# A change to a kernel

A Trainium2 kernel in Tile for eight cores. Each change is traced through the code before it is run; then its result is given, and at the end why.

## The inputs

From the reference program:

~~~python
kernel_name = 'mk_seq_preln_d1_jaxref_r8_46ca5b'
~~~

The reference program's inputs, by name, type and shape, before any split over the cores:

~~~text
L0_attn_x: bfloat16 [8, 512, 128]
L0_attn_Wk: bfloat16 [128, 128]
L0_attn_bk: bfloat16 [128]
L0_attn_Wv: bfloat16 [128, 512]
L0_attn_bv: bfloat16 [512]
L0_attn_Wf: bfloat16 [512, 128]
L0_attn_bf: bfloat16 [128]
L0_ffn_w_q: bfloat16 [128, 512]
L0_ffn_w_k: bfloat16 [128, 512]
L0_ffn_w_gate: bfloat16 [128, 64]
L0_ffn_value_experts: bfloat16 [8, 8, 128, 64]
L0_ffn_output_experts: bfloat16 [8, 8, 64, 128]
~~~

## The kernel

This version passes the check below.

~~~python
from concourse import mybir
F32 = mybir.dt.float32
BF = mybir.dt.bfloat16
HF = mybir.dt.float16
ALU = mybir.AluOpType
ACT = mybir.ActivationFunctionType
AX = mybir.AxisListType
def input_shard_spec():
    return {"L0_attn_x": (("core_a", "core_b", "hbm"), None, None)}
def kernel(tc, ins, outs):
    nc = tc.nc
    out = outs[0]
    x_d = ins["L0_attn_x"]
    NT = 4
    gdram = [nc.dram_tensor(f"gate_rows{t}", [64, 128], BF) for t in range(NT)]
    from contextlib import ExitStack
    with ExitStack() as es:
        cst = es.enter_context(tc.sbuf_pool(name="cst", bufs=1))
        per = es.enter_context(tc.sbuf_pool(name="per", bufs=1))
        gp = es.enter_context(tc.sbuf_pool(name="gp", bufs=2))
        g1p = es.enter_context(tc.sbuf_pool(name="g1p", bufs=1))
        wk = es.enter_context(tc.sbuf_pool(name="wk", bufs=2))
        pp = es.enter_context(tc.sbuf_pool(name="pp", bufs=6))
        ps_sc = es.enter_context(tc.psum_pool(name="ps_sc", bufs=2))
        ps_one = es.enter_context(tc.psum_pool(name="ps_one", bufs=1))
        ps_py = es.enter_context(tc.psum_pool(name="ps_py", bufs=4))
        xb = cst.tile([128, NT, 128], BF, name="xb")
        nc.sync.dma_start(out=xb[:, 0, :], in_=x_d[0, 0:128, :])
        nc.sync.dma_start(out=xb[:, 1:NT, :], in_=x_d[0, 128:512, :].rearrange("(t p) d -> p t d", p=128))
        Wk = cst.tile([128, 128], BF, name="Wk")
        nc.scalar.dma_start(out=Wk[:], in_=ins["L0_attn_Wk"][:, :])
        Wv = cst.tile([128, 512], BF, name="Wv")
        nc.sync.dma_start(out=Wv[:], in_=ins["L0_attn_Wv"][:, :])
        bias = cst.tile([128, 768], BF, name="bias")
        nc.vector.memset(bias[:], 0.0)
        nc.scalar.dma_start(out=bias[0:1, 0:128], in_=ins["L0_attn_bk"][:].unsqueeze(0))
        nc.scalar.dma_start(out=bias[0:1, 128:640], in_=ins["L0_attn_bv"][:].unsqueeze(0))
        nc.scalar.dma_start(out=bias[0:1, 640:768], in_=ins["L0_attn_bf"][:].unsqueeze(0))
        e0 = cst.tile([128, 128], BF, name="e0")
        nc.vector.memset(e0[:], 0.0)
        nc.vector.memset(e0[0:1, :], 1.0)
        Wf = cst.tile([128, 4, 128], BF, name="Wf")
        nc.sync.dma_start(out=Wf[:], in_=ins["L0_attn_Wf"][:, :].rearrange("(c p) d -> p c d", p=128))
        Wf32 = cst.tile([128, 4, 128], F32, name="Wf32")
        Wg = cst.tile([128, 64], BF, name="Wg")
        nc.sync.dma_start(out=Wg[:], in_=ins["L0_ffn_w_gate"][:, :])
        Wq2 = cst.tile([128, 512], BF, name="Wq2")
        nc.sync.dma_start(out=Wq2[:], in_=ins["L0_ffn_w_q"][:, :])
        Wk2 = cst.tile([128, 512], BF, name="Wk2")
        nc.sync.dma_start(out=Wk2[:], in_=ins["L0_ffn_w_k"][:, :])
        VE = cst.tile([128, 8, 8, 64], BF, name="VE")
        for e in range(8):
            nc.sync.dma_start(out=VE[:, :, e, :], in_=ins["L0_ffn_value_experts"][e, :, :, :].rearrange("h d k -> d h k"))
        OE = cst.tile([128, 4, 8, 128], BF, name="OE")
        for h in range(8):
            nc.sync.dma_start(
                out=OE[64 * (h % 2) : 64 * (h % 2) + 64, h // 2, :, :],
                in_=ins["L0_ffn_output_experts"][:, h, :, :].rearrange("e k d -> k e d"),
            )
        ones_f = cst.tile([128, 128], F32, name="ones_f")
        nc.vector.memset(ones_f[:], 1.0)
        id_f = cst.tile([128, 128], F32, name="id_f")
        nc.gpsimd.affine_select(
            out=id_f[:], in_=ones_f[:], pattern=[[-1, 128]], compare_op=ALU.is_equal, fill=0.0, base=0, channel_multiplier=1
        )
        id_h = cst.tile([128, 128], HF, name="id_h")
        nc.vector.tensor_copy(id_h[:], id_f[:])
        id_b = cst.tile([128, 128], BF, name="id_b")
        nc.vector.tensor_copy(id_b[:], id_f[:])
        neg4 = cst.tile([128, 4, 128], BF, name="neg4")
        nc.vector.memset(neg4[:].rearrange("p a q -> p (a q)"), 0.0)
        nc.gpsimd.affine_select(
            out=neg4[:], in_=neg4[:], pattern=[[0, 4], [1, 128]], compare_op=ALU.is_ge, fill=-1e30, base=0, channel_multiplier=-1
        )
        mhalf = cst.tile([128, NT], F32, name="mhalf")
        nc.vector.memset(mhalf[:], -0.5)
        QM = [per.tile([128, 4, 4, 128], HF, name=f"QM{t}") for t in range(NT)]
        qM2 = [per.tile([128, 4, 2, 128], BF, name=f"qM2_{t}") for t in range(NT)]
        nc.vector.memset(QM[0][:].rearrange("p s j q -> p (s j q)").bitcast(F32), 0.0)
        KT = per.tile([128, NT, 4, 128], HF, name='KT')
        Qx = [per.tile([128, 16, 4, 8], HF, name=f"Qx{t}") for t in range(NT)]
        Kx = [per.tile([128, 16, 4, 8], HF, name=f"Kx{t}") for t in range(NT)]
        Vh = [per.tile([128, 16, 33], BF, name=f"Vh{t}") for t in range(NT)]
        Vl = [per.tile([128, 16, 32], BF, name=f"Vl{t}") for t in range(NT)]
        V2 = [per.tile([128, 8, 65], BF, name=f"V2_{t}") for t in range(NT)]
        def zero_pads(t):
            if t > 0:
                nc.gpsimd.memset(QM[t][:].rearrange("p s j q -> p (s j q)").bitcast(F32), 0.0)
            nc.gpsimd.memset(qM2[t][:].rearrange("p c j q -> p (c j q)").bitcast(F32), 0.0)
        def pads(t):
            nc.gpsimd.memset(Qx[t][:, :, 3, :], 0.0)
            nc.gpsimd.memset(Kx[t][:, :, 3, :], 0.0)
            nc.gpsimd.memset(Vh[t][:, :, 32:33], 1.0)
            nc.gpsimd.memset(V2[t][:, :, 64:65], 1.0)
        pads(0)
        kT2 = [per.tile([128, 4, 128], BF, name=f"kT2_{t}") for t in range(NT)]
        x2T_ = [per.tile([128, 2, 128], HF, name=f"x2T{t}") for t in range(NT)]
        gm_ = [per.tile([128, 8, 8], BF, name=f"gm{t}") for t in range(NT)]
        gmB = [None] * NT
        gmX = [[] for _ in range(NT)]
        xx1 = [per.tile([128, 128], F32, name=f"xx1_{t}") for t in range(NT)]
        xn = [per.tile([128, 128], F32, name=f"xn{t}") for t in range(NT)]
        own = [per.tile([128, 128], BF, name=f"own{t}") for t in range(NT)]
        every = [per.tile([128, 8, 128], BF, name=f"every{t}") for t in range(NT)]
        def rstd_of(var, n, tag):
            ve = wk.tile([128, n], F32, name=f"ve_{tag}", tag=f"ve_{tag}")
            nc.vector.tensor_scalar(ve[:], var, 1e-5, None, op0=ALU.add)
            r = wk.tile([128, n], F32, name=f"r_{tag}", tag=f"r_{tag}")
            nc.gpsimd.tensor_tensor(r[:], ve[:], mhalf[:, 0:n], op=ALU.pow)
            return r
        mv1 = per.tile([128, NT, 2], F32, name="mv1")
        def ln1(ts):
            for t in ts:
                st = wk.tile([128, 6], F32, name="st", tag="st")
                nc.vector.bn_stats(st[:], xb[:, t, :])
                nc.vector.bn_aggr(mv1[:, t, :], st[:])
            return rstd_of(mv1[:, ts[0] : ts[-1] + 1, 1], len(ts), f"ln1{ts[0]}")
        def prologue(t, r1):
            x1 = wk.tile([128, 128], F32, name="x1", tag="x1")
            nc.vector.tensor_scalar(x1[:], xb[:, t, :], mv1[:, t, 0:1], r1, op0=ALU.subtract, op1=ALU.mult)
            nc.gpsimd.tensor_tensor(xx1[t][:], x1[:], xb[:, t, :], op=ALU.add)
            qx = Qx[t][:]
            xs = wk.tile([128, 2, 128], HF, name="xs", tag="xs")
            nc.vector.tensor_copy(xs[:, 0, :], x1[:])
            nc.vector.tensor_tensor(xs[:, 1, :], x1[:], xs[:, 0, :], op=ALU.subtract)
            xhv = xs[:, 0, :].rearrange("p (h d) -> p h d", d=8)
            cp = nc.vector.tensor_copy if t == 0 else nc.gpsimd.tensor_copy
            cp(qx[:, :, 0:2, :], xhv.unsqueeze(2).to_broadcast([128, 16, 2, 8]))
            cp(qx[:, :, 2, :], xs[:, 1, :].rearrange("p (h d) -> p h d", d=8))
            yield
            pt = ps_py.tile([128, 2, 128], HF, name="pt", tag="py")
            nc.tensor.transpose(pt[:, 0, :], xs[:, 0, :], id_h[:])
            nc.tensor.transpose(pt[:, 1, :], xs[:, 1, :], id_h[:])
            x1T = wk.tile([128, 2, 128], HF, name="x1T", tag="x1T")
            nc.scalar.copy(x1T[:], pt[:])
            yield
            qs = qx.rearrange("p (s j) a d -> p s (j a d)", s=4)
            pq = ps_py.tile([128, 4, 128], HF, name="pq", tag="py")
            for s in range(4):
                nc.tensor.transpose(pq[:, s, :], qs[:, s, :], id_h[:])
            if t < 2:
                for j in range(4):
                    (nc.scalar.copy if j % 2 else nc.vector.tensor_copy)(QM[t][32 * j : 32 * j + 32, :, j, :], pq[32 * j : 32 * j + 32, :, :])
            else:
                QT = wk.tile([128, 4, 128], HF, name="QT", tag="QT")
                nc.scalar.copy(QT[:], pq[:])
                for j in range(4):
                    nc.sync.dma_start(out=QM[t][32 * j : 32 * j + 32, :, j, :], in_=QT[32 * j : 32 * j + 32, :, :])
            yield
            pk = ps_py.tile([128, 128], F32, name="pk", tag="py")
            nc.tensor.matmul(pk[:], x1T[:, 0, :], Wk[:], start=True, stop=False)
            nc.tensor.matmul(pk[:], x1T[:, 1, :], Wk[:], start=False, stop=False)
            nc.tensor.matmul(pk[:], e0[:], bias[:, 0:128], start=False, stop=True)
            kx = Kx[t][:]
            pkv = pk[:].rearrange("p (h d) -> p h d", d=8)
            nc.vector.tensor_copy(kx[:, :, 0:4:2, :], pkv.unsqueeze(2).to_broadcast([128, 16, 2, 8]))
            nc.vector.tensor_tensor(kx[:, :, 1, :], pkv, kx[:, :, 0, :], op=ALU.subtract)
            yield
            pv = ps_py.tile([128, 512], F32, name="pv", tag="py")
            nc.tensor.matmul(pv[:], x1T[:, 0, :], Wv[:], start=True, stop=False)
            nc.tensor.matmul(pv[:], x1T[:, 1, :], Wv[:], start=False, stop=False)
            nc.tensor.matmul(pv[:], e0[:], bias[:, 128:640], start=False, stop=True)
            pvv = pv[:].rearrange("p (h d) -> p h d", d=32)
            nc.scalar.copy(Vh[t][:, :, 0:32], pvv)
            nc.vector.tensor_tensor(Vl[t][:], pvv, Vh[t][:, :, 0:32], op=ALU.subtract)
            yield
            ks = kx.rearrange("p (s j) a d -> p s (j a d)", s=4)
            pk2 = ps_py.tile([128, 4, 128], HF, name="pk2", tag="py")
            for s in range(4):
                nc.tensor.transpose(pk2[:, s, :], ks[:, s, :], id_h[:])
            nc.vector.tensor_copy(KT[:, t, :, :], pk2[:])
            yield
        cnt = [0]
        def attn1_units(t):
            kbs = [t] + list(range(t))
            out_ = []
            for u in range(2):
                st = {}
                for i, kb in enumerate(kbs):
                    for ss in range(2):
                        out_.append((t, u, st, kb, 2 * u + ss, ss, i == 0 and ss == 0, i == len(kbs) - 1, i == len(kbs) - 1 and ss == 1))
            return out_
        P = {}
        def sc_exp(n, unit):
            t, u, st, kb, s_, ss, first, lastkb, fin = unit
            sc = ps_sc.tile([128, 4, 128], F32, name="sc", tag="sc")
            nc.tensor.matmul(sc[:], KT[:, kb, s_, :], QM[t][:, s_, :, :], start=True, stop=kb != t)
            if kb == t:
                nc.tensor.matmul(sc[:], id_b[:], neg4[:], start=False, stop=True)
            p = pp.tile([128, 4, 128], F32, name="p", tag="p")
            nc.scalar.activation(p[:], sc[:], ACT.Exp)
            hi = p[:].bitcast(BF).rearrange("p h (q two) -> p h q two", two=2)[:, :, :, 1]
            lo = pp.tile([128, 4, 128], BF, name="lo", tag="lo")
            eng = nc.gpsimd if n % 5 in (1, 3) else nc.vector
            eng.tensor_tensor(lo[:], p[:], hi, op=ALU.subtract)
            P[n] = (hi, lo)
        def pv_unit(n, unit):
            t, u, st, kb, s_, ss, first, lastkb, fin = unit
            hi, lo = P.pop(n)
            if first:
                st["acc"] = ps_one.tile([128, 8, 33], F32, name="acc", tag="acc1")
            acc = st["acc"]
            for j in range(4):
                h = 4 * s_ + j
                a = 4 * ss + j
                nc.tensor.matmul(acc[:, a, :], hi[:, j, :], Vh[kb][:, h, :], start=first and j == 0, stop=False, skip_group_check=True)
                nc.tensor.matmul(acc[:, a, 0:32], hi[:, j, :], Vl[kb][:, h, :], start=False, stop=False, skip_group_check=True)
            for j in range(4):
                h = 4 * s_ + j
                a = 4 * ss + j
                nc.tensor.matmul(acc[:, a, :], lo[:, j, :], Vh[kb][:, h, :], start=False, stop=lastkb, skip_group_check=True)
            if fin:
                rs = wk.tile([128, 8], F32, name="rs", tag="rs")
                nc.vector.reciprocal(rs[:], acc[:, :, 32])
                nc.vector.tensor_tensor(
                    o1[:, t, 8 * u : 8 * u + 8, :], acc[:, :, 0:32], rs[:].unsqueeze(2).to_broadcast([128, 8, 32]), op=ALU.mult
                )
        def gelu(o1, n):
            g = g1p.tile([128, n, 4, 128], F32, name="g", tag=f"g{n}")
            nc.scalar.activation(g[:].rearrange("p t c n -> p (t c n)"), o1.rearrange("p t h d -> p (t h d)"), ACT.Gelu)
            return g
        def post1(t, g):
            pg = ps_py.tile([128, 4, 128], F32, name="pg", tag="py")
            for c in range(4):
                nc.tensor.transpose(pg[:, c, :], g[:, c, :], id_f[:])
            gT = wk.tile([128, 4, 128], F32, name="gT", tag="gT")
            nc.scalar.copy(gT[:], pg[:])
            yield
            pw = ps_py.tile([128, 128], F32, name="pw", tag="py")
            nc.tensor.matmul(pw[:], e0[:], bias[:, 640:768], start=True, stop=False)
            for c in range(4):
                nc.tensor.matmul(pw[:], gT[:, c, :], Wf32[:, c, :], start=False, stop=c == 3)
            nc.vector.tensor_tensor(xn[t][:], pw[:], xx1[t][:], op=ALU.add)
            yield
        def gates(t):
            st = wk.tile([128, 6], F32, name="st2", tag="st")
            nc.vector.bn_stats(st[:], xn[t][:])
            mv = wk.tile([128, 2], F32, name="mv2", tag="mv2")
            nc.vector.bn_aggr(mv[:], st[:])
            r = rstd_of(mv[:, 1:2], 1, "ln2")
            x2 = wk.tile([128, 128], F32, name="x2", tag="x2")
            nc.vector.tensor_scalar(x2[:], xn[t][:], mv[:, 0:1], r[:], op0=ALU.subtract, op1=ALU.mult)
            x2s = wk.tile([128, 2, 128], HF, name="x2s", tag="x2s")
            nc.vector.tensor_copy(x2s[:, 0, :], x2[:])
            nc.vector.tensor_tensor(x2s[:, 1, :], x2[:], x2s[:, 0, :], op=ALU.subtract)
            yield
            yield
            pt = ps_py.tile([128, 2, 128], HF, name="pt2", tag="py")
            nc.tensor.transpose(pt[:, 0, :], x2s[:, 0, :], id_h[:])
            nc.tensor.transpose(pt[:, 1, :], x2s[:, 1, :], id_h[:])
            x2T = x2T_[t]
            nc.vector.tensor_copy(x2T[:], pt[:])
            yield
            pl = ps_py.tile([128, 8, 8], F32, name="pl", tag="py")
            plf = pl[:].rearrange("p h e -> p (h e)")
            nc.tensor.matmul(plf, x2T[:, 0, :], Wg[:], start=True, stop=False)
            nc.tensor.matmul(plf, x2T[:, 1, :], Wg[:], start=False, stop=True)
            lmax = wk.tile([128, 8], F32, name="lmax", tag="lmax")
            nc.vector.tensor_reduce(lmax[:], pl[:], axis=AX.X, op=ALU.max)
            oh = wk.tile([128, 8, 8], F32, name="oh", tag="oh")
            nc.vector.tensor_tensor(oh[:], pl[:], lmax[:].unsqueeze(2).to_broadcast([128, 8, 8]), op=ALU.is_equal)
            th = wk.tile([128, 8], F32, name="th", tag="th")
            nc.scalar.activation(th[:], lmax[:], ACT.Tanh, scale=0.5)
            gt = wk.tile([128, 8], F32, name="gt", tag="gt")
            nc.vector.tensor_scalar(gt[:], th[:], 0.5, 0.5, op0=ALU.mult, op1=ALU.add)
            gm = gm_[t]
            nc.vector.tensor_tensor(gm[:], oh[:], gt[:].unsqueeze(2).to_broadcast([128, 8, 8]), op=ALU.mult)
            yield
            yield
            pgm = ps_py.tile([64, 128], BF, name="pgm", tag="py")
            nc.tensor.transpose(pgm[:], gm[:].rearrange("p h e -> p (h e)"), id_b[:])
            gmT = wk.tile([64, 128], BF, name="gmT", tag="gmT")
            nc.vector.tensor_copy(gmT[:], pgm[:])
            nc.sync.dma_start(out=gdram[t][:, :], in_=gmT[:])
            gmB[t] = gp.tile([128, 4, 8, 128], BF, name=f"gmB{t}", tag="gmB")
            for h2 in range(2):
                src = gdram[t][:, :].rearrange("(hp two e) n -> two hp (e n)", two=2, e=8)[h2, :, :]
                nc.sync.dma_start(
                    out=gmB[t][64 * h2 : 64 * h2 + 64, :, :, :].rearrange("p hp e n -> p hp (e n)"), in_=src.partition_broadcast(64)
                )
            yield
        def values(t):
            x2T = x2T_[t]
            for W in (Wq2, Wk2):
                pq = ps_py.tile([128, 4, 128], F32, name="pq2", tag="py")
                for c in range(4):
                    nc.tensor.matmul(pq[:, c, :], W[:, 128 * c : 128 * c + 128], x2T[:, 0, :], start=True, stop=True)
                if W is Wk2:
                    nc.scalar.copy(kT2[t][:], pq[:])
                else:
                    nc.scalar.copy(qM2[t][0:64, :, 0, :], pq[0:64, :, :])
                    nc.vector.tensor_copy(qM2[t][64:128, :, 1, :], pq[64:128, :, :])
                yield
            gmv = lambda h: gm_[t][:, h, :].unsqueeze(1).to_broadcast([128, 64, 8])
            va = None
            G = [None, None]
            for i in range(11):
                if i < 8:
                    h = i
                    if h % 4 == 0:
                        G[h // 4] = wk.tile([128, 4, 64, 8], BF, name="G", tag="G")
                    py = ps_py.tile([128, 64, 8], F32, name="py", tag="py")
                    nc.tensor.matmul(py[:], x2T[:, 0, :], VE[:, h, :, :].rearrange("p e k -> p k e"), start=True, stop=True)
                    Gh = G[h // 4][:, h % 4, :, :]
                    if h in (2, 3, 6):
                        nc.vector.tensor_tensor(Gh, py[:], gmv(h), op=ALU.mult)
                    else:
                        Y = wk.tile([128, 64, 8], BF, name="Y", tag="Y")
                        nc.scalar.copy(Y[:], py[:])
                        (nc.gpsimd if h in (0, 4) else nc.vector).tensor_tensor(Gh, Y[:], gmv(h), op=ALU.mult)
                if i in (6, 10):
                    hg = i // 8
                    if va is None:
                        va = ps_py.tile([128, 8, 64], F32, name="va", tag="py")
                    for e in range(8):
                        nc.tensor.matmul(
                            va[:, 4 * hg : 4 * hg + 4, :], id_b[:], G[hg][:, :, :, e], start=hg == 0 and e == 0, stop=e == 7, skip_group_check=True
                        )
                yield
            nc.scalar.copy(V2[t][:, :, 0:64], va[:])
            yield
        def attn2(t):
            units = [(u, kb) for u in range(2) for kb in range(t + 1)]
            ps = {}
            acc = None
            L = 2
            for n in range(len(units) + L):
                if n < len(units):
                    u, kb = units[n]
                    sc = ps_sc.tile([128, 4, 128], F32, name="sc2", tag="sc")
                    for c_ in range(2):
                        c = 2 * u + c_
                        nc.tensor.matmul(sc[:, 2 * c_ : 2 * c_ + 2, :], kT2[kb][:, c, :], qM2[t][:, c, :, :], start=c_ == 0, stop=True, skip_group_check=True)
                    p = pp.tile([128, 4, 128], BF, name="p2", tag="p2")
                    nc.scalar.activation(p[:], sc[:], ACT.Exp, scale=0.125)
                    if kb == t:
                        nc.gpsimd.affine_select(
                            out=p[:], in_=p[:], pattern=[[0, 4], [1, 128]], compare_op=ALU.is_ge, fill=0.0, base=0, channel_multiplier=-1
                        )
                    ps[n] = p
                if n >= L:
                    u, kb = units[n - L]
                    p = ps.pop(n - L)
                    if kb == 0:
                        acc = ps_one.tile([128, 4, 65], F32, name="acc2", tag="acc2")
                    for c in range(4):
                        nc.tensor.matmul(
                            acc[:, c, :], p[:, c, :], V2[kb][:, 4 * u + c, :], start=kb == 0 and c == 0, stop=kb == t, skip_group_check=True
                        )
                    if kb == t:
                        rs = wk.tile([128, 4], F32, name="rs2", tag="rs2")
                        nc.vector.reciprocal(rs[:], acc[:, :, 64])
                        nc.vector.tensor_tensor(
                            o2[t][:, 4 * u : 4 * u + 4, :], acc[:, :, 0:64], rs[:].unsqueeze(2).to_broadcast([128, 4, 64]), op=ALU.mult
                        )
                yield
        def out2(t):
            pf = ps_py.tile([128, 128], F32, name="pf", tag="py")
            po = ps_py.tile([128, 4, 128], BF, name="po", tag="py")
            for hp in range(4):
                nc.tensor.transpose(po[:, hp, :], o2[t][:, 2 * hp : 2 * hp + 2, :].rearrange("p a k -> p (a k)"), id_b[:])
            yield
            for hp in range(4):
                og = wk.tile([128, 8, 128], BF, name="og", tag="og")
                nc.vector.tensor_tensor(
                    og[:], po[:, hp, :].unsqueeze(1).to_broadcast([128, 8, 128]), gmB[t][:, hp, :, :], op=ALU.mult
                )
                for e in range(8):
                    nc.tensor.matmul(pf[:], og[:, e, :], OE[:, hp, e, :], start=hp == 0 and e == 0, stop=hp == 3 and e == 7)
                yield
            nc.vector.tensor_tensor(own[t][:], pf[:], xn[t][:], op=ALU.add)
            send(t)
            yield
        def send(t):
            with tc.collective(replica_groups=[list(range(8))], shared_outs=[every[t][:]], sems=1) as cc:
                (recv,) = cc.sems
                cc.remote_dma_broadcast_einops(every[t][:], own[t][:], remote_sem=recv, repeat="R p f -> S p R f")
                cc.wait_inc(recv, 16, acquire=[every[t][:]])
            nc.sync.dma_start(out=out[:, 128 * t : 128 * t + 128, :].rearrange("r p d -> p r d"), in_=every[t][:])
        o1 = per.tile([128, NT, 16, 32], F32, name="o1")
        o2 = [per.tile([128, 8, 64], BF, name=f"o2_{t}") for t in range(NT)]
        units = [x for t in range(NT) for x in attn1_units(t)]
        L = 3
        def zip_(*gens):
            gens = list(gens)
            while gens:
                for g in list(gens):
                    try:
                        next(g)
                        yield
                    except StopIteration:
                        gens.remove(g)
        def seq(*gens):
            for g in gens:
                yield from g
        def pre(t):
            pads(t)
            zero_pads(t)
            yield from prologue(t, state["rb"][:, t - 1 : t])
        def pg_(ts):
            g = gelu(o1[:, ts[0] : ts[-1] + 1, :, :], len(ts))
            for _ in range(3):
                yield
            yield from zip_(*[seq(post1(t, g[:, i, :, :]), gates(t)) for i, t in enumerate(ts)])
        state = {}
        def stage2():
            yield from values(0)
            for t in range(NT):
                a = seq(attn2(t), out2(t))
                if t < NT - 1:
                    yield from zip_(a, values(t + 1))
                else:
                    yield from a
        def fills():
            yield 0
            state["W"] = nc.gpsimd.tensor_copy(Wf32[:], Wf[:])
            for _ in pre(2):
                yield 0
            for _ in pre(3):
                yield 0
            yield 15
            for _ in pg_([0, 1]):
                yield 15
            for _ in values(0):
                yield 19
            yield 27
            for _ in pg_([2]):
                yield 27
        with tc.manual_schedule(engines={mybir.EngineType.PE}):
            ra = ln1([0])
            p0 = prologue(0, ra[:, 0:1])
            next(p0)
            state["rb"] = ln1([1, 2, 3])
            for _ in zip_(p0, pre(1)):
                pass
            zero_pads(0)
            f = fills()
            f2 = stage2()
            nxt = next(f)
            for n in range(len(units) + L):
                if n < len(units):
                    sc_exp(n, units[n])
                if nxt is not None and n >= nxt:
                    nxt = next(f, None)
                if n >= L:
                    pv_unit(n - L, units[n - L])
            while nxt is not None:
                nxt = next(f, None)
            for _ in pg_([3]):
                pass
            for t in range(NT):
                for _ in seq(values(t) if t else iter(()), attn2(t), out2(t)):
                    pass
~~~

## The check

Each version is built for the chip and then run in the instruction-level simulator with its race detector on. The run must end, and the outputs must be finite and agree with the reference within bounds. A version can fail by a data race, a semaphore race, a deadlock, NaN or inf, wrong values, a read of memory that it has not written, or a refusal by the build. The simulator fills memory that was never written with NaN and refuses most reads of bytes that still belong to an earlier tile. Tile gives a tile its slot at its first write; tiles of one tag take their slots in the order in which the code first writes them, while other ready work may be reordered; a deadlock over slots is found when the kernel is built.

## Change 1, to the kernel above

~~~diff
--- before.py
+++ after.py
@@ -23,7 +23,8 @@
         pp = es.enter_context(tc.sbuf_pool(name="pp", bufs=6))
         ps_sc = es.enter_context(tc.psum_pool(name="ps_sc", bufs=2))
         ps_one = es.enter_context(tc.psum_pool(name="ps_one", bufs=1))
-        ps_py = es.enter_context(tc.psum_pool(name="ps_py", bufs=4))
+        ps_py = es.enter_context(tc.psum_pool(name="ps_py", bufs=3))
+        ps_a1 = es.enter_context(tc.psum_pool(name="ps_a1", bufs=2))
         xb = cst.tile([128, NT, 128], BF, name="xb")
         nc.sync.dma_start(out=xb[:, 0, :], in_=x_d[0, 0:128, :])
         nc.sync.dma_start(out=xb[:, 1:NT, :], in_=x_d[0, 128:512, :].rearrange("(t p) d -> p t d", p=128))
@@ -198,7 +199,7 @@
             t, u, st, kb, s_, ss, first, lastkb, fin = unit
             hi, lo = P.pop(n)
             if first:
-                st["acc"] = ps_one.tile([128, 8, 33], F32, name="acc", tag="acc1")
+                st["acc"] = ps_a1.tile([128, 8, 33], F32, name="acc", tag="acc1")
             acc = st["acc"]
             for j in range(4):
                 h = 4 * s_ + j
@@ -404,10 +405,9 @@
             yield from zip_(*[seq(post1(t, g[:, i, :, :]), gates(t)) for i, t in enumerate(ts)])
         state = {}
         def stage2():
-            yield from values(0)
-            for t in range(NT):
+            for t in range(3):
                 a = seq(attn2(t), out2(t))
-                if t < NT - 1:
+                if t < 2:
                     yield from zip_(a, values(t + 1))
                 else:
                     yield from a
@@ -418,7 +418,7 @@
                 yield 0
             for _ in pre(3):
                 yield 0
-            yield 15
+            yield 14
             for _ in pg_([0, 1]):
                 yield 15
             for _ in values(0):
@@ -426,7 +426,9 @@
             yield 27
             for _ in pg_([2]):
                 yield 27
-        with tc.manual_schedule(engines={mybir.EngineType.PE}):
+            for _ in zip_(seq(attn2(0), out2(0)), values(1)):
+                yield 27
+        if True:
             ra = ln1([0])
             p0 = prologue(0, ra[:, 0:1])
             next(p0)
@@ -435,7 +437,6 @@
                 pass
             zero_pads(0)
             f = fills()
-            f2 = stage2()
             nxt = next(f)
             for n in range(len(units) + L):
                 if n < len(units):
@@ -446,8 +447,9 @@
                     pv_unit(n - L, units[n - L])
             while nxt is not None:
                 nxt = next(f, None)
-            for _ in pg_([3]):
+            for _ in zip_(pg_([3]), values(2)):
                 pass
-            for t in range(NT):
-                for _ in seq(values(t) if t else iter(()), attn2(t), out2(t)):
-                    pass
+            for _ in zip_(seq(attn2(1), out2(1)), values(3)):
+                pass
+            for _ in zip_(seq(attn2(2), out2(2)), seq(attn2(3), out2(3))):
+                pass
~~~

### Trace

1. Hunks in order.
 - Pools: `ps_py` drops from `bufs=4` to `bufs=3`; a new PSUM pool `ps_a1` gets `bufs=2`.
 - `pv_unit`: tag `acc1` moves from `ps_one` to `ps_a1`.
 - `stage2`: loops over three tiles and loses `values(0)`.
 - `fills`: the gate before `pg_([0, 1])` goes from `yield 15` to `yield 14`.
 - `fills`: a new tail zips `seq(attn2(0), out2(0))` with `values(1)`.
 - `tc.manual_schedule` on PE becomes `if True:`.
 - `f2 = stage2()` is removed.
 - The end becomes three zips, over `pg_([3])`/`values(2)`, tile 1/`values(3)`, and tile 2/tile 3.

2. PSUM space. The tags are now sc (2 slots), acc2 (1), py (3) and acc1 (2). The widest tile is [128, 4, 128] F32, 2048 bytes per partition, so each slot is one bank: 2 + 1 + 3 + 2 = 8 banks. The Trainium skill's PSUM page gives 8 banks of 2 KiB per partition, so the sum fits exactly.

3. Tag `acc1` with two slots. `st` is a fresh dict per (t, u), and `if first:` makes one tile per u. The accumulators are written one after another, and each is released by the `reciprocal` and `tensor_tensor` at `fin`. Two slots only loosen the earlier single slot.

4. PE order without `manual_schedule`. Could a `start=False` matmul on `acc[:, 1, :]` move ahead of the `start=True` matmul on `acc[:, 0, :]`? That would lose a partial sum, because the first matmul clears written-bits over the whole bank. Dependencies inside a PSUM tile are kept per bank, and TensorE pairs in one bank get queue order, so the code's order holds within `acc`, `acc2`, `va`, `sc` and `pf`.

5. Slots of tag py, now three. In the zip of `out2(0)` with `values(1)`, the candidates for being live together are po, pf, va and one py, four tiles for three slots. Does a cycle form?
 - po and pf are released by the `og` products, the `pf` matmuls and the `own` add. Those need `gmB`, `OE` and `xn`, and no later py tile.
 - va needs the later py tiles, which need one slot; that slot comes back when pf or po ends.
 - PE is no longer pinned, so the pf matmuls can proceed while a py first write is held. No cycle is visible.

6. Last zip, tiles 2 and 3, with `acc2` at one slot.
 - First writes come in the order t2u0, t3u0, t2u1, t3u1.
 - t3u0 waits for t2u0, which needs the p2 tiles of t2 units 0, 1, 2. In code order p2 runs t2n0, t3n0, t2n1, t3n1, t2n2: five of six slots, so t2u0 finishes.
 - t3u0 then needs at most t3n0, t3n1, t3n2, t2n3, t3n3 live, again five.
 - Tag og (two slots): og of tile 3 may hold one slot while pf of tile 3 waits, and og of tile 2 cycles through the other until po is released.
 The chain drains.

7. `gmB` with two slots. `gmB[2]` is written first in `pg_([2])`, and its slot frees after `out2(0)`. `out2(0)` reads `gmB[0]` only, so the held DMA does not gate it.

8. The gate, by hand. `attn1_units(t)` gives 2 × (t + 1) × 2 units.
 - t=0 has 4 units (indices 0 to 3).
 - t=1 has 8 (indices 4 to 11).
 - t=2 has 12 (12 to 23).
 - t=3 has 16 (24 to 39).
 Index 11 is t=1, u=1, kb=0, ss=1 with `fin` true. It alone writes `o1[:, 1, 8:16, :]`.

9. When does index 11 reach `pv_unit`? `L = 3` before the loop, and `pv_unit(n - L, units[n - L])` runs it at n = 14. Inside a trip the order is `sc_exp(n, ...)`, then `nxt = next(f, None)` when `n >= nxt`, then `pv_unit`. So at n = 14 the fill is traced before `pv_unit(11)`.

10. When does `gelu` start?
 - The first `next(f)` returns 0 before the loop.
 - `prologue` has six yields, so `pre(2)` takes n = 0 to 5 and `pre(3)` takes n = 6 to 11.
 - At n = 12 `pre(3)` ends and `yield 14` returns, giving nxt = 14.
 - n = 13 does nothing to f.
 - At n = 14, `next(f)` enters `pg_([0, 1])`. Its first line is `g = gelu(o1[:, ts[0] : ts[-1] + 1, :, :], len(ts))`, and the three waiting yields come only after it.
 With `yield 15` this line ran at n = 15, one trip after unit 11.

11. Does anything write `o1[:, 1, 8:16, :]` before that read? `o1 = per.tile([128, NT, 16, 32], F32, name="o1")` has no memset. Its only writer is the `fin` block of `pv_unit`. By n = 13 units 0 to 10 have run, so t=0 is complete (`fin` at 1 and 3) and t=1 has only u=0 (`fin` at 7).
 The activation over `o1[:, 0:2]` therefore covers 8 × 32 = 256 floats per partition that no earlier instruction writes. Could Tile order it after unit 11? Dependencies follow the traced order, so the later write becomes a write-after-read and is held behind the Gelu. The read precedes the write on every schedule.

12. What the read meets. `o1` is in pool `per` with `bufs=1` and its own tag, so those bytes belong to `o1` and were never written. The simulator's fill there is NaN. Gelu would carry it through `pg`, `gT`, the `Wf32` matmul and `xn[1]` if the run went on.

13. The later gates. `yield 27` for `pg_([2])`: unit 23 is traced at n = 26, so the read at n = 27 or later follows it. `pg_([3])` runs after the loop. Only the tile 0/1 gate is early.

14. Weighing. Bank and slot counts close. The Gelu at n = 14 reads the upper half of tile 1's heads before `pv_unit(11)` writes them, with no schedule that avoids it. The forecast is a read of never-written SBUF, with NaN as its consequence further on.

Verdict before the run: it reads memory that it has not written, or goes out of bounds (chance of passing: 3 in 100).

### Result

The version read memory that it had not written, or went out of bounds.

~~~text
concourse.bass_interp.WorkerFailure: Worker process crashed during simulation: 1 (exit code 1), 2 (exit code 1), 3 (exit code 1), 4 (exit code 1), 5 (exit code 1), 6 (exit code 1), 7 (exit code 1), 8 (exit code 1)
Worker 1 raised RuntimeError: Attempt to read data for sbuf tensor o1_244 (id: 82) accessed memory that's partially uninitialized
(The other workers' errors are in this exception's `raised`, and on stderr.)
~~~

## Trying a fix

Step 11 already found it: the uninitialised read of sbuf tensor o1_244 is the Gelu over `o1[:, 0:2]`, entered at n = 14 through `yield 14`, before `pv_unit(11)` writes `o1[:, 1, 8:16, :]`. All eight workers crashed; the text shows Worker 1. The gate must open after n = 14.

~~~diff
--- before.py
+++ after.py
@@ -419,5 +419,5 @@
             for _ in pre(3):
                 yield 0
-            yield 14
+            yield 15
             for _ in pg_([0, 1]):
                 yield 15
~~~

With 15, `pv_unit(11)` is traced at n = 14 and the Gelu at n = 15, so every float of `o1[:, 0:2]` has an earlier writer. The gate for tile 2 stays at 27, after unit 23 at n = 26. PSUM stays at 8 banks. The remaining risk is three `py` slots, one `acc2` slot and unpinned PE order in the zips. Each chain appears to drain, so a pass is likely. Chance of passing: 86 in 100.

The patched version passed the check.

The run confirms that `yield 15` cures the fault: no read of unwritten bytes is left, and the three zips end with right values, as does PE without `manual_schedule`. It was not run on a chip. The move is the least one, since the gate is tested before `pv_unit` in each trip. It gives up the change's one-trip-earlier gate and keeps every other hunk. The later gates need no mending.

## Why change 1 failed

The rule comes from Tile's dependency tracking: dependencies follow the traced order, so a write traced after a read is held behind that read and cannot be its producer. Before the change `yield 15` protected these lines, because it put the Gelu one trip after the write.

A chip would be harmed too (not run): it would apply Gelu to whatever bytes SBUF held, and those feed `xn[1]` and the output.

The trace in hindsight. Steps 9 to 11 decided it and hold: unit 11 at n = 14, the Gelu call earlier in that same trip, and `o1` without any other writer. Step 12's NaN path was not run, since the simulator refused the read first.

The crash came during simulation, so the build had already accepted the bank sum of step 2 and found none of the slot deadlocks doubted in steps 5 to 7. The failing run did not show how those zips behave in simulation. The patched version keeps them, the final zip of step 6 included, and passed, so no second fault that this check finds was hidden behind the first.

To carry over. When a change moves a generator's gate in a software-pipelined loop, compute the trip in which the last producer is traced and the order of calls inside that trip. A reader traced earlier in the same trip than its writer is ordered before it.
